# A change to a kernel

A Trainium2 kernel in raw Bass for eight cores. Each change is traced through the code before it is run; then its result is given, and at the end why.

## The inputs

From the reference program:

~~~python
kernel_name = 'mk_flamingo_gated_d2_seqx_r8_c17f87'
~~~

The reference program's inputs, by name, type and shape, before any split over the cores:

~~~text
x: float32 [8, 256, 128]
ctx_1024: float32 [8, 256, 128]
g_xattn: float32 [2]
g_ffn: float32 [2]
L0_ffn_weight: float8_e4m3fn [128, 128]
L0_ffn_weight_scale: float32 []
L0_ffn_bias: float32 [128]
L1_xattn_wq: float32 [128, 128]
L1_xattn_wk: float32 [128, 128]
L1_xattn_wv: float32 [128, 128]
L1_xattn_wo: float32 [128, 128]
L1_xattn_rel_bias: float32 [32, 16]
L1_ffn_wg: float32 [128, 8]
L1_ffn_w1: float32 [8, 128, 128]
L1_ffn_w3: float32 [8, 128, 128]
~~~

## The kernel

This version passes the check below. Parts that the changes do not touch are left out, as marked.

~~~python
import math
from contextlib import ExitStack
import numpy as np
import concourse.bass as bass
from concourse import mybir
CORES = 8
S, D, H = 256, 128, 16
DH = D // H
P = 128
NT = S // P
NE = 8
EPS = 1e-5
NBUCKETS, MAXDIST = 32, 128
FP8_MAX = 448.0
NEG = -1.0e30
HG = 4
NG = H // HG
NP = H // 2
SLOTS = 8
ROWS = SLOTS * DH
Q_HIGH, Q_MID, Q_LOW = slice(0, 3), slice(3, 6, 2), slice(4, 5)
K_HIGH, K_MID, K_LOW = slice(2, 5), slice(1, 6, 4), slice(0, 1)
MAX_SLOT = 6
UNITS0 = 3 * NG
PIECES = 4
W = NT * S - P
DVE_HEADS = (2, 5, 8, 10, 12, 14, 15)
def on_diagonal(n):
    return n % 3 == 0
def unit_heads(n):
    g, k = divmod(n, 3)
    return range(HG * g, HG * g + HG) if k == 0 else range(HG * g + 2 * (k - 1), HG * g + 2 * k)
def last_unit(p):
    return 3 * (p // 2) + 1 + p % 2
# ... lines 35 to 53 left out
        for kb in range(NT):
# ... lines 55 to 80 left out
        for kb in range(NT):
# ... lines 82 to 87 left out
DECODE_STEPS = 9
EARLY = 2
LAG = (4.2, 3.2, 2.2, 1.2)
WARM = 12
PB = 3
DVE_STACKS = (range(NP), ())
DVE_Q = ((0, 1, 3), (0,))
ORDER0, ORDER1 = order_of_layer0(), order_of_layer1()
TOTAL = dict(
# ... lines 97 to 106 left out
    scale=3, xsw=2, fp8=8, qz=2, qzT=2, qzc=2, ff=2, x2=2, x2T=2, x2c=2, q1p=2, qsa=1,
# ... lines 108 to 110 left out
def gated_two_layer_kernel(nc, x, ctx_n, ctx_t, g_x, g_f, w8, w8s, b8, wq, wk, wv, wo, rel, wg, w1, w3,
                           onehot, out):
    f32, bf16, i32, u8 = mybir.dt.float32, mybir.dt.bfloat16, mybir.dt.int32, mybir.dt.uint8
    ALU, ACT, AX = mybir.AluOpType, mybir.ActivationFunctionType, mybir.AxisListType
    SCALE = 1.0 / math.sqrt(DH)
    dist_d = nc.dram_tensor("bias_by_distance", [H, 2 * S], f32).ap()
    with ExitStack() as ctx:
        def sb(name, shape, dt=f32):
            return ctx.enter_context(nc.sbuf_tensor(name, shape, dt))
        def pb(name):
            return ctx.enter_context(nc.psum_tensor(name, [P, 512], f32))
        sems = {n: ctx.enter_context(nc.semaphore(n)) for n in TOTAL}
        idf, idb = sb("idf", [P, P]), sb("idb", [P, P], bf16)
        causal = sb("causal", [P, HG, P], bf16)
        minus_half, before = sb("minus_half", [P, NT]), sb("before", [P, NE, NE])
# ... lines 126 to 148 left out
        probs = [sb("probs0", [P, PB, HG, S + P]), sb("probs1", [P, PB, HG, NT * S])]
# ... lines 150 to 159 left out
        diag = sb("diag", [P, 2, 4, P])
        pS, pE, pO, pX = ([pb(f"p{n}{i}") for i in range(2)] for n in "SEOX")
        half_bf = {id(t): t[:, :].bitcast(bf16) for t in pS + pE + pO + pX}
        pS.append(pX[1])
        scratch, blank = sb("scratch", [P, NT]), sb("blank", [P, 512], bf16)
        block = ctx.enter_context(nc.Block())
        def by_head(t):
            return t[:, :, :].rearrange("p c (h e) -> p (c h) e", e=DH)
        def slots(t, which):
            return t[:, :, which, :]
        HALF = NT * H // 2
        def query_row(c, h):
            return h // (H // 2) * HALF + c * (H // 2) + h % (H // 2)
        def key_row(c, h):
            return c * H + h
        def half_of(t, i):
            return t[:, :, i * D // 2:(i + 1) * D // 2].rearrange("p c (h e) -> p c h e", e=DH)
        def half_slots(t, i, which):
            return t[:, i * HALF:(i + 1) * HALF, which, :]
        def of_chunk(t, c):
            return t.rearrange("p (i c h) e -> p i c h e", i=2, c=NT)[:, :, c, :, :]
        def by_half(bank):
            return bank[:, 0:D].rearrange("p (i h e) -> p i h e", i=2, e=DH)
        def out_copied(layer, g):
            if layer == 0:
                return "ocv0", g + 1
            return ("oc1", g + 1) if g < 2 else ("ocv1", g - 1)
        def repeated(t, n):
            return t.unsqueeze(2).to_broadcast([P, t.shape[1], n, DH])
        def piece(t, i):
            return t[:, 2 * i:2 * i + 2, :].rearrange("p a s -> p (a s)")
        def queries_bank(layer, i):
            return (((pS[0], ("S", 0)), (pX[0], "X0"), (pE[0], ("E", 0)), (pO[0], ("O", 0))),
                    ((pE[0], ("E", 0)), (pE[1], ("E", 1)), (pX[0], "X0"), (pE[0], ("E", 0))))[layer][i]
        def keys_bank(i):
            return ((pE[0], ("E", 0)), (pE[1], ("E", 1)), (pO[0], ("O", 0)), (pO[1], ("O", 1)))[i]
        def queries_copied(layer, i):
            by_dve = i in DVE_Q[layer]
            return f"Q{layer}v" if by_dve else f"Q{layer}a", sum((j in DVE_Q[layer]) == by_dve for j in range(i + 1))
        def keys_copied(i):
            return "K0a", 2 * (i + 1)
        def maxima_copied(layer, p):
            by_dve = p in DVE_STACKS[layer]
            return f"B{layer}v" if by_dve else f"B{layer}a", sum((j in DVE_STACKS[layer]) == by_dve for j in range(p + 1))
        def product_banks(t):
            return ((pX[0], "X0"), (pX[1], "X1")) if t == 2 else ((pS[t % 2], ("S", t % 2)), (pE[t % 2], ("E", t % 2))) if t < 2 else \
                ((pS[0], ("S", 0)), (pE[0], ("E", 0)))
        def queries_turned(layer, i):
            return half_bf[id(queries_bank(layer, i)[0])][:, 0:2 * S]
        def keys_turned(bank, k):
            return half_bf[id(bank)][rows_of(k), 0:2 * S].rearrange("p (a s) -> p a s", a=2)
        def rows_of(k):
            return slice(ROWS * k, ROWS * (k + 1))
        def key_piece(layer, i, k):
            return kS[layer][rows_of(k), 4 * i + k:4 * i + 4:2, :]
        def other_rows(layer, k):
            return kS[layer][rows_of(1 - k), k::2, :].bitcast(f32)
        def bias_of(h):
            a = ebias[:, h, 0:S]
            return bass.AP(a.tensor, a.offset, [a.ap[0], [P, NT], [1, S]])
        @block.sync
        def _(sp):
            def load(dst, src, sem):
                sp.dma_start(dst, src).then_inc(sems[sem], 16)
            load(x_s[:, :, :], x.rearrange("(c p) d -> p c d", p=P), "ldx")
            load(relT[:, :], rel, "ldrel")
            load(ctxt[:, :], ctx_t, "ldt")
            load(wk_s[:, :], wk, "ldwk")
            load(wv_s[:, :], wv, "ldwv")
# ... lines 229 to 238 left out
            load(wo_s[:, :], wo, "ldwo")
            sp.wait_ge(sems["dist"], TOTAL["dist"])
            load(dist_d, dist[:, :], "distw")
            sp.wait_ge(sems["distw"], TOTAL["distw"])
            for g in range(NG):
                rows = bass.AP(dist_d.tensor, HG * g * 2 * S, [[1, P], [2 * S, HG], [1, W]])
                load(ebias[:, HG * g:HG * (g + 1), :], rows, "table")
            for c in range(NT):
                sp.wait_ge(sems["y"], c + 1)
                load(out[c * P:(c + 1) * P, :], y[:, c, :], "outw")
            sp.wait_ge(sems["outw"], TOTAL["outw"])
        @block.scalar
        def _(act):
            def copy(dst, src, sem):
                nc.scalar.activation(dst, src, ACT.Copy).then_inc(sems[sem], 1)
            act.dma_start(ctxn[:, :, :], ctx_n.rearrange("(c p) d -> p c d", p=P)).then_inc(sems["ldn"], 16)
            act.wait_ge(sems["filled"], 1)
            nc.scalar.activation(scratch[:, :], minus_half[:, :], ACT.Exp).then_inc(sems["warm"], 1)
            def exponentials(layer, h):
                g, j = divmod(h, HG)
                if j == 0 and g >= PB:
                    act.wait_ge(sems[f"av{layer}"], g - PB + 1)
                act.wait_ge(sems[f"st{layer}"], h + 1)
                n = NT * S if layer else S + P
                nc.scalar.activation(probs[layer][:, g % PB, j, :], pE[h % 2][:, 0:n], ACT.Exp,
                                     scale=1.0 if layer else SCALE).then_inc(sems[f"exp{layer}"], 1)
            def query_copies(layer, i):
                act.wait_ge(sems[f"q{layer}hi"], 1 if layer else NT)
                copy(half_slots(qx[layer], i, slice(1, 3)), repeated(half_slots(qx[layer], i, 0), 2), f"q{layer}dup")
            def common(layer, item):
                kind, i = item[0], item[1] if len(item) > 1 else None
                if kind == "Q out" and i not in DVE_Q[layer]:
                    act.wait_ge(sems[f"Q{layer}t"], i + 1)
                    copy(piece(qA[layer], i), queries_turned(layer, i), f"Q{layer}a")
                elif kind == "stack" and i not in DVE_STACKS[layer]:
                    act.wait_ge(sems[f"B{layer}t"], i + 1)
                    copy(qB[layer][:, i, :], half_bf[id(pX[0])][:, 0:S], f"B{layer}a")
                elif kind == "second":
                    exponentials(layer, i)
                elif kind == "out" and layer and i < 2:
                    act.wait_ge(sems[f"av{layer}"], i + 1)
                    copy(o[layer][:, i, :], pO[i % 2][:, 0:S], f"oc{layer}")
            act.wait_ge(sems["k0hi"], 1)
            copy(slots(kx[0], slice(3, 5)), repeated(kx[0][:, :, 2, :], 2), "k0dup")
            act.wait_ge(sems["k0parts"], 1)
            copy(slots(kx[0], K_MID), repeated(rk[0][:, :, :], 2), "k0mid")
            act.wait_ge(sems["rmax"], TOTAL["rmax"])
            nc.scalar.activation(tabT[:, :], relT[:, :], ACT.Exp, bias=rmax[:, 0:1]).then_inc(sems["tabT"], 1)
            for item in ORDER0:
                common(0, item)
                if item[0] == "K out":
                    act.wait_ge(sems["K0t"], item[1] + 1)
                    copy(key_piece(0, *item[1:]), keys_turned(keys_bank(item[1])[0], item[2]), "K0a")
                elif item[0] == "q high":
                    query_copies(0, item[1])
                elif item[0] == "k1 out":
                    act.wait_ge(sems["k1p"], 1)
                    copy(k1f[:, :, :].rearrange("p c d -> p (c d)"), pS[1][:, 0:S], "k1c")
                elif item[0] == "k1 high":
                    copy(slots(kx[1], K_HIGH), repeated(by_head(k1f), 3), "k1hi")
                elif item[0] == "v0":
                    copy(vals[0][:, :, :, 0:DH], ctxn[:, :, :].rearrange("p c (h e) -> p c h e", h=H), "v0c")
                elif item[0] == "gates":
                    act.wait_ge(sems["ldgates"], TOTAL["ldgates"])
                    nc.scalar.activation(tg[:, :], g_s[:, :], ACT.Tanh).then_inc(sems["tg"], 1)
                elif item[0] == "table":
                    act.wait_ge(sems["tabTt"], TOTAL["tabTt"])
                    copy(tab[:, :], pS[1][0:NBUCKETS, 0:H], "tab")
                elif item[0] == "write":
                    act.wait_ge(sems["distp"], TOTAL["distp"])
                    copy(dist[:, :], pX[1][0:H, :], "dist")
                elif item[0] == "K1 out":
                    i, k = item[1:]
                    act.wait_ge(sems["K1t"], i + 1)
                    if i == 0:
                        act.wait_ge(sems["blank1"], TOTAL["blank1"])
                    copy(key_piece(1, i, k), keys_turned((pS + pE)[i if i < 2 else i + 1], k), "K1s")
            act.wait_ge(sems["wc"], 2)
            copy(wqc[:, :], pS[0][:, 0:D], "wcc")
            copy(wgc[:, :], pS[0][:, D:D + NE], "wcc")
            for i, (w, bank) in enumerate(((w1c, pS[1]), (w1c, pE[0]), (w3c, pE[1]), (w3c, pS[0]))):
                act.wait_ge(sems["wc"], 3 + i)
                copy(w[:, i % 2 * 4 * D:(i % 2 + 1) * 4 * D], bank[:, :], "wcc")
            act.wait_ge(sems["ldwo"], TOTAL["ldwo"])
            nc.scalar.activation(wog[:, :], wo_s[:, :], ACT.Copy, scale=tg[:, 1:2]).then_inc(sems["wcc"], 1)
            act.wait_ge(sems["v1p"], 1)
            copy(vals[1][:, :, :, 0:DH], pE[0][:, 0:S].rearrange("p (c h e) -> p c h e", c=NT, h=H), "v1c")
            for c in range(NT):
                act.wait_ge(sems["qzT"], c + 1)
                copy(qzT[:, c * P:(c + 1) * P], half_bf[id(pX[c])][:, 0:P], "qzc")
            for c in range(NT):
                act.wait_ge(sems["x2T"], c + 1)
                copy(x2T[:, c * P:(c + 1) * P], pX[c][:, 0:P], "x2c")
            act.wait_ge(sems["rstd2"], TOTAL["rstd2"])
            act.wait_ge(sems["q1p"], 2)
            nc.scalar.activation(of_chunk(qx[1][:, :, 0, :], 1), by_half(pS[1]), ACT.Copy, scale=rs[2][:, 1:2]).then_inc(sems["qsa"], 1)
            act.wait_ge(sems["qsa"], 1)
            for i in range(2):
# ... lines 337 to 343 left out
            def half_tanh(t):
                act.wait_ge(sems["h1"], t + 1)
                if t >= 2:
                    act.wait_ge(sems["sil"], t - 1)
                nc.scalar.activation(th[:, t % 2, :], product_banks(t)[0][0][:, :], ACT.Tanh, scale=rh[:, t // 2:t // 2 + 1]).then_inc(sems["th"], 1)
            def diagonals(t):
                for j in range(4):
                    e = 4 * (t % 2) + j
                    nc.scalar.activation(diag[:, t - 2, j, :], idf[:, :], ACT.Copy, scale=gk[:, 1, e:e + 1]).then_inc(sems["dga"], 1)
            act.wait_ge(sems["rstd3"], TOTAL["rstd3"])
            half_tanh(0)
            act.wait_ge(sems["by_rs"], 2)
            act.wait_ge(sems["lgs"], TOTAL["lgs"])
            for c in range(NT):
                nc.scalar.activation(ge[:, c, :], lgs[:, c, :], ACT.Exp, bias=nmr[:, c:c + 1], scale=rs[3][:, c:c + 1]).then_inc(sems["gexp"], 1)
            half_tanh(1)
            act.wait_ge(sems["gk"], TOTAL["gk"])
# ... lines 361 to 365 left out
        def _(pool):
            def fill(ins):
                ins.then_inc(sems["filled"], 1)
# ... lines 369 to 388 left out
            def root(i):
                pool.wait_ge(sems[f"stats{i}"], TOTAL[f"stats{i}"])
                r = rs[i] if i < 3 else rh
                pool.tensor_tensor(r[:, :], r[:, :], minus_half[:, :], ALU.pow).then_inc(sems[f"rstd{i}"], 1)
# ... lines 393 to 415 left out
            pool.wait_ge(sems["ldw8"], TOTAL["ldw8"])
            pool.tensor_scalar(b8g[:, :], b8_s[:, :], tg[:, 2:3], None, ALU.mult).then_inc(sems["b8g"], 1)
            root(1)
            pool.wait_ge(sems["b8g"], TOTAL["b8g"])
# ... lines 420 to 423 left out
            for item in ORDER1:
                if item[0] == "bias" and item[1] not in DVE_HEADS:
                    h = item[1]
                    pool.wait_ge(sems["exp1"], h + 1)
                    pu = probs[1][:, h // HG % PB, h % HG, :].rearrange("p (c t) -> p c t", c=NT)
                    pool.tensor_tensor(pu, pu, bias_of(h), ALU.mult).then_inc(sems["pmp1"], 1)
            pool.wait_ge(sems["half"], TOTAL["half"])
            root(3)
            pool.wait_ge(sems["rstd3"], TOTAL["rstd3"])
            pool.tensor_scalar(rs[3][:, :], rh[:, :], 2.0, None, ALU.mult).then_inc(sems["by_rs"], 1)
            pool.wait_ge(sems["by_rs"], 1)
            pool.wait_ge(sems["nm1"], TOTAL["nm1"])
            pool.tensor_tensor(nmr[:, :], nm1[:, :], rs[3][:, :], ALU.mult).then_inc(sems["by_rs"], 1)
            pool.tensor_scalar(rsq[:, :], rs[3][:, :], half[:, 0:1], None, ALU.mult).then_inc(sems["by_rs"], 1)
            pool.wait_ge(sems["by_rs"], 3)
            pool.tensor_tensor(rsq[:, :], rsq[:, :], rs[3][:, :], ALU.mult).then_inc(sems["by_rs"], 1)
            pool.wait_ge(sems["gk"], TOTAL["gk"])
            for t in range(2):
                pool.wait_ge(sems["ev"], t + 1)
                pool.tensor_tensor(ev[:, t, :, :], ev[:, t, :, :], gk[:, 0, 4 * t:4 * t + 4].unsqueeze(2).to_broadcast([P, 4, D]),
                                   ALU.mult).then_inc(sems["mix"], 1)
                pool.wait_ge(sems["mix"], 3 * t + 1)
                pool.tensor_tensor(ev[:, t, 0:2, :], ev[:, t, 0:2, :], ev[:, t, 2:4, :], ALU.add).then_inc(sems["mix"], 1)
# ... lines 447 to 450 left out
        def _(dve):
            v = nc.vector
            def raised(ins, sem):
                ins.then_inc(sems[sem], 1)
            for t in (kx[0], qx[0], kx[1], qx[1]):
                raised(v.memset(t[:, :, MAX_SLOT:, :].rearrange("p n s e -> p n (s e)").bitcast(f32), 0.0), "blank")
            raised(v.memset(other_rows(0, 0), 0.0), "blank")
            def stats(i, src, ready):
                for c in range(NT):
                    if ready:
                        dve.wait_ge(sems[ready], c + 1)
                    v.bn_stats(bn[i][:, c, :], src[:, c, :]).then_inc(sems[f"stats{i}"], 1)
                for c in range(NT):
                    dve.wait_ge(sems[f"stats{i}"], c + 1)
# ... lines 465 to 468 left out
                else:
                    v.tensor_scalar(rh[:, :], mv[i][:, :, 1], EPS, 4.0, ALU.add, ALU.mult).then_inc(sems[f"stats{i}"], 1)
            def scaled(c):
                return of_chunk(qx[0][:, :, 0, :], c), d0[:, c, :].rearrange("p (i h e) -> p i h e", i=2, e=DH)
            def split_half(i):
                rests = rq[0][:, i * HALF:(i + 1) * HALF, :]
                for c in range(NT):
                    dve.wait_ge(sems["q0hi"], c + 1)
                    rows = slice(i * HALF + c * H // 2, i * HALF + (c + 1) * H // 2)
                    v.scalar_tensor_tensor(out=rq[0][:, rows, :], in0=scaled(c)[1][:, i, :, :], scalar=rs[0][:, c:c + 1],
                                           in1=qx[0][:, rows, 0, :], op0=ALU.mult, op1=ALU.subtract).then_inc(sems["q0parts"], 1)
                dve.wait_ge(sems["q0parts"], 3 * i + 2)
                v.tensor_copy(half_slots(qx[0], i, Q_MID), repeated(rests, 2)).then_inc(sems["q0parts"], 1)
                dve.wait_ge(sems["q0parts"], 3 * i + 3)
                v.tensor_tensor(half_slots(qx[0], i, Q_LOW.start), rests, half_slots(qx[0], i, Q_MID.start),
                                ALU.subtract).then_inc(sems["q0low"], 1)
# ... lines 485 to 499 left out
            for c in range(NT):
                high, src = scaled(c)
                v.tensor_scalar(high, src, rs[0][:, c:c + 1], None, ALU.mult).then_inc(sems["q0hi"], 1)
            split_half(0)
            def decode(step):
# ... lines 505 to 509 left out
                raised((
# ... lines 511 to 514 left out
                    lambda: v.tensor_tensor(fa[:, :], fa[:, :], fb[:, :], ALU.add),
                    lambda: v.tensor_scalar(i2[:, :], i1[:, :], 7, None, ALU.logical_shift_right),
                    lambda: v.tensor_copy(fb[:, :], i2[:, :]),
                    lambda: v.tensor_scalar(fb[:, :], fb[:, :], -(2.0 ** -7), 2.0 ** -8, ALU.mult, ALU.add),
                    lambda: v.tensor_tensor(w8b[:, :], fa[:, :], fb[:, :], ALU.mult),
                )[step](), "decode")
            def stack_piece(layer, i):
                dve.wait_ge(sems[f"Q{layer}t"], i + 1)
                v.tensor_copy(piece(qA[layer], i), queries_turned(layer, i)).then_inc(sems[f"Q{layer}v"], 1)
            def stack_maxima(layer, p):
                dve.wait_ge(sems[f"B{layer}t"], p + 1)
                v.tensor_copy(qB[layer][:, p, :], half_bf[id(pX[0])][:, 0:S]).then_inc(sems[f"B{layer}v"], 1)
            def maxima(layer, n):
                dve.wait_ge(sems[f"s{layer}"], n + 1)
                slot = qx[layer][:, :, MAX_SLOT, 0]
                if layer:
                    dst, width = slot[:, query_row(0, n):query_row(1, n) + 1:H // 2], S
                else:
                    c, hs = 0 if on_diagonal(n) else 1, unit_heads(n)
                    dst, width = slot[:, query_row(c, hs.start):query_row(c, hs.start) + len(hs)], P if on_diagonal(n) else S
                v.tensor_reduce(dst, pS[n % 3][:, :].rearrange("p (n k) -> p n k", k=width), AX.X, ALU.max,
                                negate=True).then_inc(sems[f"max{layer}"], 1)
            def out_copy(layer, g):
                dve.wait_ge(sems[f"av{layer}"], g + 1)
                v.tensor_copy(o[layer][:, g, :], pO[g % 2][:, 0:S]).then_inc(sems[f"ocv{layer}"], 1)
            def heads_out(layer, last):
                hs = slice(HG * EARLY, H) if last else slice(0, HG * EARLY)
                n = hs.stop - hs.start
                dve.wait_ge(sems[f"oT{layer}"], NG if last else EARLY)
                ot = [pX[c][:, :].rearrange("p (h r) -> p h r", h=H)[:, hs, :] for c in range(NT)]
                for c in range(NT):
                    v.reciprocal(rd[layer][:, c, hs], ot[c][:, :, DH]).then_inc(sems[f"rd{layer}"], 1)
                for c in range(NT):
                    dve.wait_ge(sems[f"rd{layer}"], c + 1 + (NT if last else 0))
                    v.tensor_tensor(at[layer][:, c, :].rearrange("p (h e) -> p h e", h=H)[:, hs, :], ot[c][:, :, 0:DH],
                                    rd[layer][:, c, hs].unsqueeze(2).to_broadcast([P, n, DH]), ALU.mult).then_inc(sems[f"at{layer}"], 1)
            for item in ORDER0:
                if item[0] == "Q out" and item[1] in DVE_Q[0]:
                    stack_piece(0, item[1])
                elif item[0] == "q rest":
                    split_half(1)
                elif item[0] == "first":
                    maxima(0, item[1])
                elif item[0] == "stack" and item[1] in DVE_STACKS[0]:
                    stack_maxima(0, item[1])
                elif item[0] == "k1 rest":
                    dve.wait_ge(sems["k1hi"], 1)
                    v.tensor_tensor(rk[1][:, :, :], by_head(k1f), kx[1][:, :, K_HIGH.start, :], ALU.subtract).then_inc(sems["k1rest"], 1)
                elif item[0] == "k1 low":
# ... lines 564 to 575 left out
            dve.wait_ge(sems["tg"], TOTAL["tg"])
            raised(v.tensor_scalar(half[:, :], tg[:, 3:4], 0.5, None, ALU.mult), "half")
            for c in range(NT):
                dve.wait_ge(sems["at0"], NT + c + 1)
                v.scalar_tensor_tensor(out=x1[:, c, :], in0=at[0][:, c, :], scalar=tg[:, 0:1], in1=x_s[:, c, :],
                                       op0=ALU.mult, op1=ALU.add).then_inc(sems["x1"], 1)
            stats(1, x1, "x1")
            for c in range(NT):
                v.tensor_scalar(d1[:, c, :], x1[:, c, :], mv[1][:, c, 0:1], None, ALU.subtract).then_inc(sems["d1"], 1)
            dve.wait_ge(sems["d1"], NT)
            v.tensor_reduce(amax[:, :], d1[:, :, :], AX.X, ALU.max, apply_absolute_value=True).then_inc(sems["scale"], 1)
            dve.wait_ge(sems["scale"], 1)
            v.tensor_scalar(xs[:, :], amax[:, :], 1e-12 * math.sqrt(EPS), None, ALU.max).then_inc(sems["scale"], 1)
            dve.wait_ge(sems["scale"], 2)
            v.reciprocal(inv[:, :], xs[:, :]).then_inc(sems["scale"], 1)
            dve.wait_ge(sems["scale"], TOTAL["scale"])
            for c in range(NT):
                v.tensor_scalar(yq[:, c, :], d1[:, c, :], inv[:, c:c + 1], FP8_MAX, ALU.mult, ALU.mult).then_inc(sems["fp8"], 1)
            for c in range(NT):
                dve.wait_ge(sems["fp8"], c + 1)
                v.tensor_scalar(mg[:, c, :].bitcast(i32), yq[:, c, :].bitcast(i32), 0x7F800000, None, ALU.bitwise_and).then_inc(sems["fp8"], 1)
            for c in range(NT):
                dve.wait_ge(sems["fp8"], NT + c + 1)
                v.tensor_scalar(mg[:, c, :], mg[:, c, :], 2.0 ** -6, 1.5 * 2.0 ** 20, ALU.max, ALU.mult).then_inc(sems["fp8"], 1)
            for c in range(NT):
                dve.wait_ge(sems["fp8"], 2 * NT + c + 1)
# ... lines 602 to 606 left out
            v.scalar_tensor_tensor(out=xsw[:, :], in0=xs[:, :], scalar=w8s_s[:, 0:1], in1=rs[1][:, :],
                                   op0=ALU.mult, op1=ALU.mult).then_inc(sems["xsw"], 1)
            dve.wait_ge(sems["xsw"], 1)
            v.tensor_scalar(xsw[:, :], xsw[:, :], tg[:, 2:3], 1.0 / FP8_MAX, ALU.mult, ALU.mult).then_inc(sems["xsw"], 1)
            dve.wait_ge(sems["xsw"], TOTAL["xsw"])
            for c in range(NT):
                dve.wait_ge(sems["ff"], c + 1)
                dve.wait_ge(sems["x1b"], c + 1)
                v.scalar_tensor_tensor(out=x2[:, c, :], in0=pO[c][:, 0:D], scalar=xsw[:, c:c + 1], in1=x1b[:, c, :],
                                       op0=ALU.mult, op1=ALU.add).then_inc(sems["x2"], 1)
            stats(2, x2, "x2")
            dve.wait_ge(sems["rstd2"], TOTAL["rstd2"])
            dve.wait_ge(sems["q1p"], 1)
            v.tensor_scalar(of_chunk(qx[1][:, :, 0, :], 0), by_half(pS[0]), rs[2][:, 0:1], None, ALU.mult).then_inc(sems["q1hi"], 1)
            for i in range(2):
                rests = rq[1][:, i * HALF:(i + 1) * HALF, :]
                for c in range(NT):
                    if i == 0:
                        dve.wait_ge(sems["qsa" if c else "q1hi"], 1)
                    rows = slice(i * HALF + c * H // 2, i * HALF + (c + 1) * H // 2)
                    v.scalar_tensor_tensor(out=rq[1][:, rows, :], in0=by_half(pS[c])[:, i, :, :], scalar=rs[2][:, c:c + 1],
                                           in1=qx[1][:, rows, 0, :], op0=ALU.mult, op1=ALU.subtract).then_inc(sems["q1parts"], 1)
                dve.wait_ge(sems["q1parts"], 3 * i + 2)
                v.tensor_copy(half_slots(qx[1], i, Q_MID), repeated(rests, 2)).then_inc(sems["q1parts"], 1)
                dve.wait_ge(sems["q1parts"], 3 * i + 3)
                v.tensor_tensor(half_slots(qx[1], i, Q_LOW.start), rests, half_slots(qx[1], i, Q_MID.start),
                                ALU.subtract).then_inc(sems["q1low"], 1)
            done = 0
            for item in ORDER1:
                if item[0] == "Q out" and item[1] in DVE_Q[1]:
                    stack_piece(1, item[1])
                elif item[0] == "first":
                    maxima(1, item[1])
                elif item[0] == "out" and item[1] >= 2:
                    out_copy(1, item[1])
                elif item[0] == "heads":
                    heads_out(1, item[1])
                elif item[0] == "bias" and item[1] in DVE_HEADS:
                    h = item[1]
                    if not done:
                        dve.wait_ge(sems["table"], TOTAL["table"])
                        done = 1
                    dve.wait_ge(sems["exp1"], h + 1)
                    pu = probs[1][:, h // HG % PB, h % HG, :].rearrange("p (c t) -> p c t", c=NT)
                    v.tensor_tensor(pu, pu, bias_of(h), ALU.mult).then_inc(sems["pmv1"], 1)
            dve.wait_ge(sems["atT"], 2)
            v.tensor_copy(atT[:, P:S], pO[1][:, 0:P]).then_inc(sems["atv"], 1)
            dve.wait_ge(sems["x3T"], 2)
            v.tensor_copy(x3T[:, P:S], pS[1][:, 0:P]).then_inc(sems["x3v"], 1)
            for c in range(NT):
                dve.wait_ge(sems["wo"], c + 1)
                v.tensor_tensor(x3[:, c, :], x2[:, c, :], pX[c][:, 0:D], ALU.add).then_inc(sems["x3"], 1)
            stats(3, x3, "x3")
            dve.wait_ge(sems["lg"], TOTAL["lg"])
            v.tensor_copy(lgs[:, :, :], pO[1][:, 0:NT * NE].rearrange("p (c e) -> p c e", c=NT)).then_inc(sems["lgs"], 1)
            dve.wait_ge(sems["lgs"], TOTAL["lgs"])
            v.tensor_reduce(nm1[:, :], lgs[:, :, :], AX.X, ALU.max, negate=True).then_inc(sems["nm1"], 1)
            best, mine = [lgs[:, :, :].unsqueeze(d).to_broadcast([P, NT, NE, NE]) for d in (2, 3)]
            v.tensor_tensor(above[:, :, :, 1, :], best, mine, ALU.is_equal).then_inc(sems["above"], 1)
            v.tensor_tensor(above[:, :, :, 0, :], best, mine, ALU.is_gt).then_inc(sems["above"], 1)
            dve.wait_ge(sems["above"], 1)
            dve.wait_ge(sems["masked"], TOTAL["masked"])
            v.tensor_tensor(above[:, :, :, 1, :], above[:, :, :, 1, :], before[:, :, :].unsqueeze(1).to_broadcast([P, NT, NE, NE]),
                            ALU.mult).then_inc(sems["ties"], 1)
            dve.wait_ge(sems["above"], TOTAL["above"])
            dve.wait_ge(sems["ties"], TOTAL["ties"])
            v.tensor_reduce(rank[:, :, :], above[:, :, :, :, :].rearrange("p c e k f -> p c e (k f)"), AX.X, ALU.add).then_inc(sems["rank"], 1)
            dve.wait_ge(sems["rank"], TOTAL["rank"])
            def silu(t):
                dve.wait_ge(sems["th"], t + 1)
                v.scalar_tensor_tensor(out=sil[:, t % 2, :], in0=th[:, t % 2, :], scalar=1.0, in1=product_banks(t)[0][0][:, :],
                                       op0=ALU.add, op1=ALU.mult).then_inc(sems["sil"], 1)
            def experts(t, cols=slice(0, 4 * D)):
                dve.wait_ge(sems["sil"], t + 1)
                dve.wait_ge(sems["h3"], t + 1)
                v.tensor_tensor(ev[:, t, :, :].rearrange("p e d -> p (e d)")[:, cols], sil[:, t % 2, cols], product_banks(t)[1][0][:, cols],
                                ALU.mult).then_inc(sems["ev"], 1)
            silu(0)
            dve.wait_ge(sems["gexp"], TOTAL["gexp"])
            v.scalar_tensor_tensor(out=gk[:, :, :], in0=rank[:, :, :], scalar=2.0, in1=ge[:, :, :],
                                   op0=ALU.is_lt, op1=ALU.mult).then_inc(sems["gk"], 1)
            experts(0)
            dve.wait_ge(sems["gk"], TOTAL["gk"])
# ... lines 690 to 695 left out
            dve.wait_ge(sems["by_rs"], TOTAL["by_rs"])
            v.tensor_tensor(sc[:, :], gr[:, :], rsq[:, :], ALU.mult).then_inc(sems["gsum"], 1)
            silu(2)
            experts(2)
# ... lines 700 to 704 left out
            v.scalar_tensor_tensor(out=ya[:, :], in0=ev[:, 0, 0, :], scalar=sc[:, 0:1], in1=x3[:, 0, :],
                                   op0=ALU.mult, op1=ALU.add).then_inc(sems["part"], 1)
            dve.wait_ge(sems["mix"], TOTAL["mix"])
            v.tensor_tensor(ev[:, 1, 0, :], ev[:, 1, 0, :], ev[:, 1, 1, :], ALU.add).then_inc(sems["part"], 1)
            dve.wait_ge(sems["part"], TOTAL["part"])
            for c, sums, rest in ((0, ev[:, 1, 0, :], ya[:, :]), (1, pO[1][:, 0:D], x3[:, 1, :])):
                if c:
                    dve.wait_ge(sems["acc"], TOTAL["acc"])
                v.scalar_tensor_tensor(out=y[:, c, :], in0=sums, scalar=sc[:, c:c + 1], in1=rest,
                                       op0=ALU.mult, op1=ALU.add).then_inc(sems["y"], 1)
        @block.tensor
        def _(pe):
            mm, tr = nc.tensor.matmul, nc.tensor.transpose
            read_by = {}
            def take(bank, sem=None, k=None):
                if bank in read_by:
                    reader, count = read_by[bank]
                    pe.wait_ge(sems[reader], count)
                read_by[bank] = (sem, k)
            def turn_piece(bank, src, row, i, sem):
                dst = half_bf[id(bank)]
                for a in range(2):
                    for c in range(NT):
                        n = row(c, 2 * (2 * i + a))
                        last = tr(dst[:, a * S + c * P:a * S + (c + 1) * P], src[:, n:n + 2, :, :].rearrange("p h s e -> p (h s e)"), idb[:, :])
                last.then_inc(sems[sem], 1)
            def turn_queries(layer, i):
                if i % 2 == 0:
                    pe.wait_ge(sems[f"q{layer}dup"], i // 2 + 1)
                    pe.wait_ge(sems[f"q{layer}low"], i // 2 + 1)
                bank, name = queries_bank(layer, i)
                take(name, *queries_copied(layer, i))
                turn_piece(bank, qx[layer], query_row, i, f"Q{layer}t")
            def operands(layer, stack, h):
                return stack[layer][:, h // 2, :], kS[layer][:, h, :]
            def first_pass(layer, n):
                dst = pS[n % 3]
                take("X1" if n % 3 == 2 else ("S", n % 3), f"max{layer}", n + 1)
                if layer == 0 and n == 0:
                    pe.wait_ge(sems["filled"], 6)
                if layer == 0 and n % 3 == 0:
                    copied, k = keys_copied(n // 3)
                    pe.wait_ge(sems[copied], k)
                    copied, k = queries_copied(0, n // 3)
                    pe.wait_ge(sems[copied], k)
                if layer and n % HG == 0:
                    copied, k = queries_copied(1, n // HG)
                    pe.wait_ge(sems[copied], k)
                if layer:
                    q, k = operands(1, qA, n)
                    for c in range(NT):
                        last = mm(dst[:, c * S:(c + 1) * S], q[:, c * P:(c + 1) * P], k, start=True, stop=True)
                elif on_diagonal(n):
                    mm(dst[:, :], idb[:, :], causal[:, :, :].rearrange("p h k -> p (h k)"), start=True, stop=False, skip_group_check=True)
                    for j, h in enumerate(unit_heads(n)):
                        q, k = operands(0, qA, h)
                        last = mm(dst[:, j * P:(j + 1) * P], q[:, 0:P], k[:, 0:P], start=False, stop=(j == HG - 1), skip_group_check=True)
                else:
                    diagonal = dst[:, :].rearrange("p (h k) -> p h k", k=S)[:, :, P:S]
                    mm(diagonal, idb[:, :], causal[:, 0:2, :], start=True, stop=False, skip_group_check=True)
                    for j, h in enumerate(unit_heads(n)):
                        q, k = operands(0, qA, h)
                        last = mm(dst[:, j * S:(j + 1) * S], q[:, P:S], k, start=False, stop=(j == 1), skip_group_check=True)
                last.then_inc(sems[f"s{layer}"], 1)
            def turn_maxima(layer, p):
                take("X0", *maxima_copied(layer, p))
                pe.wait_ge(sems[f"max{layer}"], 2 * p + 2 if layer else last_unit(p) + 1)
                dst = half_bf[id(pX[0])]
                for c in range(NT):
                    n = query_row(c, 2 * p)
                    last = tr(dst[:, c * P:(c + 1) * P], qx[layer][:, n:n + 2, :, :].rearrange("p h s e -> p (h s e)"), idb[:, :])
                last.then_inc(sems[f"B{layer}t"], 1)
            def second_pass(layer, h):
                dst = pE[h % 2]
                take(("E", h % 2), f"exp{layer}", h + 1)
                copied, k = maxima_copied(layer, h // 2)
                pe.wait_ge(sems[copied], k)
                q, k = operands(layer, qB, h)
                mm(dst[:, 0:S], k[:, 0:P], q, start=True, stop=True)
                if layer:
                    last = mm(dst[:, S:2 * S], k[:, P:S], q, start=True, stop=True)
                else:
                    last = mm(dst[:, S:S + P], k[:, P:S], q[:, P:S], start=True, stop=True)
                last.then_inc(sems[f"st{layer}"], 1)
            def values(layer, g, kb):
                if kb == 0:
                    take(("O", g % 2), *out_copied(layer, g))
                    if layer == 0 and g == 0:
                        pe.wait_ge(sems["filled"], TOTAL["filled"])
                    if layer == 0 and g < 2:
                        mm(pO[g][:, 0:S], blank[:, 0:P], blank[:, 0:S], start=True, stop=True)
                    if g == 0:
                        pe.wait_ge(sems[f"v{layer}c"], TOTAL[f"v{layer}c"])
                    if layer:
                        in_group = [sum(h <= HG * g + HG - 1 and (h in DVE_HEADS) == dve for h in range(H)) for dve in (False, True)]
                        pe.wait_ge(sems["pmp1"], in_group[0])
                        if in_group[1]:
                            pe.wait_ge(sems["pmv1"], in_group[1])
                    else:
                        pe.wait_ge(sems["pm0"], HG * (g + 1))
                for j in range(HG):
                    rows = slice(32 * j, 32 * j + DH + 1)
                    if kb and not layer:
                        dst, src = pO[g % 2][rows, P:S], probs[0][:, g % PB, j, S:S + P]
                    else:
                        dst, src = pO[g % 2][rows, 0:S], probs[layer][:, g % PB, j, kb * S:(kb + 1) * S]
                    last = mm(dst, vals[layer][:, kb, HG * g + j, :], src, start=(kb == 0), stop=(kb == NT - 1), skip_group_check=True)
                if kb == NT - 1:
                    last.then_inc(sems[f"av{layer}"], 1)
            def turn_heads(layer, g):
                copied, k = out_copied(layer, g)
                pe.wait_ge(sems[copied], k)
                if g in (0, EARLY):
                    for c in range(NT):
                        take(f"X{c}", f"at{layer}", NT if g == 0 else NT + c + 1)
                for c in range(NT):
                    last = tr(pX[c][:, g * P:(g + 1) * P], o[layer][:, g, c * P:(c + 1) * P], idf[:, :])
                last.then_inc(sems[f"oT{layer}"], 1)
            def turn(dst, src, ident_, ready, sem):
                for c in range(NT):
                    pe.wait_ge(sems[ready], c + 1)
                    last = tr(dst[:, c * P:(c + 1) * P], src[:, c, :], ident_)
                last.then_inc(sems[sem], 1)
            def by_token(dst, lhs, w, sem):
                for c in range(NT):
                    last = mm(dst[:, c * D:(c + 1) * D], lhs[:, c * P:(c + 1) * P], w[:, :], start=True, stop=True)
                last.then_inc(sems[sem], 1)
            def common(layer, item):
                kind, i = item[0], item[1] if len(item) > 1 else None
                if kind == "Q":
# ... lines 835 to 843 left out
                elif kind == "turn":
                    turn_heads(layer, i)
            def keep_warm(bank, n):
                for _ in range(n):
                    mm(bank[:, 0:S], blank[:, 0:P], blank[:, 0:S], start=True, stop=True)
            pe.wait_ge(sems["filled"], 2)
            for i in range(WARM):
# ... lines 851 to 895 left out
            for i, (w, bank, name) in enumerate(((w1_s, pS[1], ("S", 1)), (w1_s, pE[0], ("E", 0)), (w3_s, pE[1], ("E", 1)), (w3_s, pS[0], ("S", 0)))):
                take(name, "wcc", 3 + i)
                mm(bank[:, :], center[:, :], w[:, i % 2 * 4:i % 2 * 4 + 4, :].rearrange("p e d -> p (e d)"), start=True, stop=True).then_inc(sems["wc"], 1)
            pe.wait_ge(sems["ldwv"], TOTAL["ldwv"])
            take(("E", 0), "v1c", 1)
# ... lines 901 to 909 left out
            for c in range(NT):
                pe.wait_ge(sems["qzc"], c + 1)
                take(("O", c), "x2", c + 1)
                mm(pO[c][:, 0:D], qzT[:, c * P:(c + 1) * P], w8b[:, :], start=True, stop=True).then_inc(sems["ff"], 1)
            keep_warm(pE[1], 2)
            for c in range(NT):
# ... lines 916 to 929 left out
            for c in range(NT):
                pe.wait_ge(sems["at1"], NT + c + 1)
                take(("O", c), "atv" if c else "atc", 1)
                tr(pO[c][:, 0:P], at[1][:, c, :], idf[:, :]).then_inc(sems["atT"], 1)
            pe.wait_ge(sems["wcc"], TOTAL["wcc"])
            for c in range(NT):
# ... lines 936 to 946 left out
            def expert_products(t):
                c, cols = t // 2, slice(t % 2 * 4 * D, (t % 2 + 1) * 4 * D)
                for (bank, name), w, sem, freed in zip(product_banks(t), (w1c, w3c), ("h1", "h3"), ("sil", "ev")):
                    take(name, freed, t + 1)
                    mm(bank[:, :], x3T[:, c * P:(c + 1) * P], w[:, cols], start=True, stop=True).then_inc(sems[sem], 1)
            def expert_sum(t):
                pe.wait_ge(sems["dga"], 4 * (t - 1))
                for j in range(4):
                    if j % 2 == 0:
                        pe.wait_ge(sems["ev"], t + 1 + (j // 2 if t == 3 else 0))
                    last = mm(pO[1][:, 0:D], diag[:, t - 2, j, :], ev[:, t, j, :], start=(t == 2 and j == 0), stop=(t == 3 and j == 3))
                if t == 3:
                    last.then_inc(sems["acc"], 1)
# ... lines 960 to 964 left out
def kernel(**inputs):
# ... lines 966 to 990 left out
    args = [nc.dram_tensor(n, per_core[0][n].shape, _mybir.dt.from_np(per_core[0][n].dtype), kind="ExternalInput").ap()
            for n in arguments]
    args.append(nc.dram_tensor("out", (S, D), _mybir.dt.float32, kind="ExternalOutput").ap())
# ... lines 994 to 997 left out
~~~

## The check

Each version is built for the chip and then run in the instruction-level simulator with its race detector on. The run must end, and the outputs must be finite and agree with the reference within bounds. A version can fail by a data race, a semaphore race, a deadlock, NaN or inf, wrong values, a read of memory that it has not written, or a refusal by the build. The simulator fills memory that was never written with NaN and refuses most reads of bytes that still belong to an earlier tile.

## Change 1, to the kernel above

~~~diff
--- before.py
+++ after.py
@@ -201,6 +201,15 @@
         def maxima_copied(layer, p):
             by_dve = p in DVE_STACKS[layer]
             return f"B{layer}v" if by_dve else f"B{layer}a", sum((j in DVE_STACKS[layer]) == by_dve for j in range(p + 1))
+        def scores_bank(layer, h):
+            return ((pE[0], ("E", 0)), (pE[1], ("E", 1)), (pO[1], ("O", 1)))[h % 3 if layer else h % 2]
+        def scores_read(layer, h):
+            if layer and h in DVE_HEADS:
+                return "pmv1", DVE_HEADS.index(h) + 1
+            return f"exp{layer}", h + 1
+        def group_out(layer, g):
+            i = 0 if layer else g % 2
+            return pO[i][:, 0:S], ("O", i)
         def product_banks(t):
             return ((pX[0], "X0"), (pX[1], "X1")) if t == 2 else ((pS[t % 2], ("S", t % 2)), (pE[t % 2], ("E", t % 2))) if t < 2 else \
                 ((pS[0], ("S", 0)), (pE[0], ("E", 0)))
@@ -260,8 +269,9 @@
                     act.wait_ge(sems[f"av{layer}"], g - PB + 1)
                 act.wait_ge(sems[f"st{layer}"], h + 1)
                 n = NT * S if layer else S + P
-                nc.scalar.activation(probs[layer][:, g % PB, j, :], pE[h % 2][:, 0:n], ACT.Exp,
-                                     scale=1.0 if layer else SCALE).then_inc(sems[f"exp{layer}"], 1)
+                src = scores_bank(layer, h)[0][:, 0:n]
+                dst = src if layer and h in DVE_HEADS else probs[layer][:, g % PB, j, :]
+                nc.scalar.activation(dst, src, ACT.Exp, scale=1.0 if layer else SCALE).then_inc(sems[f"exp{layer}"], 1)
             def query_copies(layer, i):
                 act.wait_ge(sems[f"q{layer}hi"], 1 if layer else NT)
                 copy(half_slots(qx[layer], i, slice(1, 3)), repeated(half_slots(qx[layer], i, 0), 2), f"q{layer}dup")
@@ -277,7 +287,7 @@
                     exponentials(layer, i)
                 elif kind == "out" and layer and i < 2:
                     act.wait_ge(sems[f"av{layer}"], i + 1)
-                    copy(o[layer][:, i, :], pO[i % 2][:, 0:S], f"oc{layer}")
+                    copy(o[layer][:, i, :], group_out(layer, i)[0], f"oc{layer}")
             act.wait_ge(sems["k0hi"], 1)
             copy(slots(kx[0], slice(3, 5)), repeated(kx[0][:, :, 2, :], 2), "k0dup")
             act.wait_ge(sems["k0parts"], 1)
@@ -536,7 +546,7 @@
                                 negate=True).then_inc(sems[f"max{layer}"], 1)
             def out_copy(layer, g):
                 dve.wait_ge(sems[f"av{layer}"], g + 1)
-                v.tensor_copy(o[layer][:, g, :], pO[g % 2][:, 0:S]).then_inc(sems[f"ocv{layer}"], 1)
+                v.tensor_copy(o[layer][:, g, :], group_out(layer, g)[0]).then_inc(sems[f"ocv{layer}"], 1)
             def heads_out(layer, last):
                 hs = slice(HG * EARLY, H) if last else slice(0, HG * EARLY)
                 n = hs.stop - hs.start
@@ -648,7 +658,8 @@
                         done = 1
                     dve.wait_ge(sems["exp1"], h + 1)
                     pu = probs[1][:, h // HG % PB, h % HG, :].rearrange("p (c t) -> p c t", c=NT)
-                    v.tensor_tensor(pu, pu, bias_of(h), ALU.mult).then_inc(sems["pmv1"], 1)
+                    src = scores_bank(1, h)[0][:, :].rearrange("p (c t) -> p c t", c=NT)
+                    v.tensor_tensor(pu, src, bias_of(h), ALU.mult).then_inc(sems["pmv1"], 1)
             dve.wait_ge(sems["atT"], 2)
             v.tensor_copy(atT[:, P:S], pO[1][:, 0:P]).then_inc(sems["atv"], 1)
             dve.wait_ge(sems["x3T"], 2)
@@ -775,8 +786,8 @@
                     last = tr(dst[:, c * P:(c + 1) * P], qx[layer][:, n:n + 2, :, :].rearrange("p h s e -> p (h s e)"), idb[:, :])
                 last.then_inc(sems[f"B{layer}t"], 1)
             def second_pass(layer, h):
-                dst = pE[h % 2]
-                take(("E", h % 2), f"exp{layer}", h + 1)
+                dst, name = scores_bank(layer, h)
+                take(name, *scores_read(layer, h))
                 copied, k = maxima_copied(layer, h // 2)
                 pe.wait_ge(sems[copied], k)
                 q, k = operands(layer, qB, h)
@@ -787,8 +798,9 @@
                     last = mm(dst[:, S:S + P], k[:, P:S], q[:, P:S], start=True, stop=True)
                 last.then_inc(sems[f"st{layer}"], 1)
             def values(layer, g, kb):
+                bank, name = group_out(layer, g)
                 if kb == 0:
-                    take(("O", g % 2), *out_copied(layer, g))
+                    take(name, *out_copied(layer, g))
                     if layer == 0 and g == 0:
                         pe.wait_ge(sems["filled"], TOTAL["filled"])
                     if layer == 0 and g < 2:
@@ -805,9 +817,9 @@
                 for j in range(HG):
                     rows = slice(32 * j, 32 * j + DH + 1)
                     if kb and not layer:
-                        dst, src = pO[g % 2][rows, P:S], probs[0][:, g % PB, j, S:S + P]
+                        dst, src = bank[rows, P:S], probs[0][:, g % PB, j, S:S + P]
                     else:
-                        dst, src = pO[g % 2][rows, 0:S], probs[layer][:, g % PB, j, kb * S:(kb + 1) * S]
+                        dst, src = bank[rows, :], probs[layer][:, g % PB, j, kb * S:(kb + 1) * S]
                     last = mm(dst, vals[layer][:, kb, HG * g + j, :], src, start=(kb == 0), stop=(kb == NT - 1), skip_group_check=True)
                 if kb == NT - 1:
                     last.then_inc(sems[f"av{layer}"], 1)
~~~

### Trace

**Step 1. Hunks in order.**
1. New helpers. `scores_bank` gives pE0/pE1 by h%2 in layer 0 and pE0/pE1/pO1 by h%3 in layer 1. `scores_read` names the last reader of a scores bank. `group_out` gives pO[g%2] in layer 0 and always pO[0] in layer 1.
2. `exponentials`: the source is the new bank. For layer 1 and h in DVE_HEADS the destination is the same PSUM bytes instead of `probs[1]`.
3. ACT "out" copy for layer 1, g<2: source pO[0].
4. DVE `out_copy`: source from `group_out`.
5. DVE bias multiply: in0 is the PSUM scores bank, the result goes to `probs[1]`.
6. `second_pass`: bank and `take` come from the helpers.
7. `values`: `take(name, …)` and the slices use `bank`.
8. `values`: the two destination slices.

**Step 2. Helper values, layer 1.** By h%3: pE0 holds h=0,3,6,9,12,15; pE1 holds 1,4,7,10,13; pO1 holds 2,5,8,11,14. The DVE heads 2,5,8,10,12,14,15 get `pmv1` counts 1 to 7. Thus 2,5,8,14 are in pO1, 10 in pE1, 12 and 15 in pE0. The conditional inside the index parses as `(h % 3) if layer else (h % 2)`, so layer 0 still has pE[h%2] with `exp0` h+1, and pO[g%2] with its old name. Layer 0 is the same program as before.

**Step 3. Operands of the in-place exponential.** Does ACT writing PSUM break a rule? The bank is `[P, 512]` fp32 and n = NT*S = 512, so it is one whole 2 KiB bank. The Trainium skill's PSUM page lets ScalarE write PSUM in 4-byte dtypes. Input and output are the same elements of one elementwise instruction on one engine. Legal, and no second engine is in the bank: PE finished by `act.wait_ge(sems["st1"], h + 1)`.

**Step 4. Operands of the DVE multiply.** `v.tensor_tensor(pu, src, bias_of(h), …)`: src is PSUM viewed `[P, 2, 256]`, bias_of is SBUF `[P, 2, 256]`, pu is SBUF `[P, 2, 256]`. The PSUM page allows VectorE at most one tensor input from PSUM; there is exactly one. The two-SBUF-input quadrant concern does not arise. The factor now reaches the multiply at fp32 rather than the stored dtype, so rounding does not get worse.

**Step 5. Does DVE see finished exponentials?** `dve.wait_ge(sems["exp1"], h + 1)` precedes, and `exp1` rises once per head on ACT in order of h. For h=2 it waits for 3, which the increment of head 2's own ACTIVATE provides. The wait covers both data and bank collision between ACT and DVE on pO1.

**Step 6. Could PE overwrite a bank still to be read by DVE?** Trips on pO1: h=2 takes with the prior entry; the printed earlier one is `take(("O", c), "x2", c + 1)`, so x2>=2, and it records (pmv1,1). h=5 waits pmv1>=1, h=8 waits pmv1>=2, h=11 waits pmv1>=3 and records (exp1,12); h=14 waits exp1>=12 and records (pmv1,6). On pE1, h=13 waits pmv1>=4, the multiply of head 10. On pE0, h=15 waits pmv1>=5, the multiply of head 12. The counts match DVE order provided biases run in ascending h, which the count `in_group` in `values` also needs. For non-DVE heads ACT is the last PSUM reader, since the pool works on `probs[1]`; `exp1` h+1 is right. Every reuse waits on the true last reader.

**Step 7. Probs slot reuse.** DVE now makes the first write of `probs[1]` for its heads. Group 3 reuses slot 0 of PB=3. Who guards head 12's write against PE reading group 0? ACT at h=12 has j=0, g=3, and waits `av1` >= 1 before its exponential, even though that one no longer writes probs. DVE's wait on exp1>=13 comes after it, so the order carries over; 14 and 15 follow on the same ACT queue. Closed by `if j == 0 and g >= PB`.

**Step 8. Does `values` read finished probs?** For g=0: pool heads 0,1,3 give pmp1>=3; DVE head 2 gives pmv1>=1. For g=3: DVE heads total 7, pool heads total 9. All 512 columns of each head are written by pu, by ACT plus pool or by DVE alone. No never-written column is read.

**Step 9. One output bank in layer 1.** values(1,0) takes ("O",0), earlier x2>=1, and records (oc1,1). values(1,1) waits oc1>=1 and records (oc1,2); values(1,2) waits oc1>=2 and records (ocv1,1); values(1,3) waits ocv1>=1 and records (ocv1,2). ACT copies g=0,1 and DVE copies 2,3 from pO[0], matching. Rows between 32j+17 and 32j+31 are not written by `values`; `mm(pO[c][:, 0:D]…)` and the layer-0 blank product `mm(pO[g][:, 0:S], blank…)` have left finite data there, over 256 columns. `heads_out` reads only entries up to DH of each 32, so that stale part does not reach the answer.

**Step 10. Slices of `bank`.** `bank` is pO[i][:, 0:S]; `bank[rows, P:S]` and `bank[rows, :]` are 128 and 256 columns, as before. Slicing an access pattern occurs elsewhere, as in `by_half(pS[c])[:, i, :, :]`.

**Step 11. Users of these banks after the layer.** `take(("O", c), "atv" if c else "atc", 1)`: c=0 waits ocv1>=2; c=1 waits pmv1>=6, the multiply of head 14. Expert products take ("E",0) with pmv1>=7 recorded by head 15, or a later entry. `turn_queries` for layer 1 takes E0 and E1 through the same table. pO1 in `expert_sum` and the logits comes later still.

**Step 12. Deadlock.** Two new back edges exist: second h+3 needs bias h for DVE heads, and values g+1 needs out g (formerly g+2). PE, ACT, DVE and the pool all walk the one ORDER1, so a cycle arises only if the list puts bias h of a DVE head after second h+3 (such as bias 2 after second 5), or out g after values g+1 (such as out 0 after values 1), with a blocking item in between. `order_of_layer1` is left out; nothing printed places them wrongly. DVE's own earlier waits, `s1` for maxima and `table`, point to PE items and to DMA work that does not depend on layer 1's later heads. The question remains open only in the unseen list.

**Step 13. Unseen PE lines.** Lines 916 to 929 and `common` are left out. An untaken `keep_warm` into pO1 or pE inside the layer would race; the printed one, `keep_warm(pE[1], 2)`, stands ahead of those lines. No verdict rests on them.

**Step 14. Weighing.** No fault follows from the printed lines. The riskiest new access is the DVE read of pO1 while PE wants head h+3, closed by `take(name, *scores_read(layer, h))`. The remaining risk is a deadlock through list order, with a bank race second. The forecast is that the version passes.

Verdict before the run: it passes the check (chance of passing: 77 in 100).

### Result

The version passed the check. It also gave the right result on a Trainium2 chip.

## Why change 1 passed

A near version failed with a data race:

~~~text
PsumBankConflict: PSUM bank conflict (core 0): PE WRITE(pO0) and the earlier Activation READ(pO0) both use PSUM bank 4, partitions 0-31, and nothing orders them: the earlier instruction is Activation instruction #80 and engine PE is only synchronized with Activation instructions through #79.
Prior Instruction I-242 : ACT Activation wait:S[av1]>=1 out=[dt.float32@o1_set:[[1024, 128], [1, 256]]] in=[dt.float32@pO0_set:[[512, 128], [1, 256]], 0, 1, 0] func=ActivationFunctionType.Copy  update:S[oc1]++1
[cut]
~~~

From that version to this one:

~~~diff
--- before.py
+++ after.py
@@ -209,5 +209,6 @@
             return f"exp{layer}", h + 1
         def group_out(layer, g):
-            return (pO[0][:, g % 2 * S:(g % 2 + 1) * S], ("O", 0) if g % 2 == 0 else "O0b") if layer else (pO[g % 2][:, 0:S], ("O", g % 2))
+            i = 0 if layer else g % 2
+            return pO[i][:, 0:S], ("O", i)
         def product_banks(t):
             return ((pX[0], "X0"), (pX[1], "X1")) if t == 2 else ((pS[t % 2], ("S", t % 2)), (pE[t % 2], ("E", t % 2))) if t < 2 else \
~~~

It holds because every reuse of a layer-1 bank waits on the engine that read it last. The tightest place is the output bank: all four groups now use pO[0], since pO[1] carries scores. `return pO[i][:, 0:S], ("O", i)` gives all four the one name ("O", 0), so `take(name, *out_copied(layer, g))` makes group 1 wait for oc1>=1, group 2 for oc1>=2 and group 3 for ocv1>=1.

The near version put groups in the two column halves of pO[0] under two names, ("O", 0) and "O0b". Its disjoint columns avoided an overwrite, but not the bank. The message shows Activation I-242, waiting av1>=1 and incrementing oc1, reading pO0 while a PE write to pO0 is ordered only through Activation #79; that write is likely group 1's values, which under the name "O0b" did not wait for oc1. The rule is the PSUM page's: two engines on the same bank × quadrant at once collide even on disjoint columns.

The score banks are the other risk. A DVE head's exponential stays in PSUM, so `return "pmv1", DVE_HEADS.index(h) + 1` makes PE wait for the DVE multiply instead of the exponential.

The trace in hindsight. The forecast was right. Step 9 decided it, listing oc1>=1, oc1>=2 and ocv1>=1 for the one bank; step 6 did the same for the scores. Recounted, both chains agree with the code. Two details are false, though neither changes the verdict. In step 4 the stored dtype is already fp32, since `probs1` takes the default `dt=f32`, so the factor's precision does not change. In step 9 DH is 128 // 16 = 8, so `values` leaves rows 32j+9 to 32j+31 unwritten, not only those from 32j+17. Step 9 argued order of reuse and did not name the disjoint-column collision that the near version met. Step 14 ranked pO1 riskiest, while the near failure lay in pO0. The pass settles, for the simulator, the doubts left open in steps 12 and 13 about ORDER1 and lines left out; step 6's ascending bias order also rested on that unseen list. The right result on the chip is a separate reported run.

To carry over. When matmul outputs are packed into one PSUM bank, check that each write waits for the other engine's read of the same bank × quadrant, even where the columns are disjoint; a wait tracked per column half does not cover the bank.
